# A change to a kernel

A Trainium2 kernel in raw Bass. Each change is traced through the code before it is run; then its result is given, and at the end why.

## The inputs

The reference program's inputs, by name, type and shape:

~~~text
x: float32 [8, 128, 128]
ctx_1024: float32 [8, 128, 128]
mask_Bx1xSxS2_if1: int32 [8, 1, 128, 128]
mask_BxSx1_ff1: float32 [8, 128, 1]
L0_xattn_Wv: float32 [128, 128]
L0_xattn_bv: float32 [128]
L0_xattn_Wk: float32 [128, 128]
L0_xattn_bk: float32 [128]
L0_xattn_Wq: float32 [128, 128]
L0_xattn_bq: float32 [128]
L0_xattn_Wo: float32 [128, 128]
L0_xattn_bo: float32 [128]
L0_xattn_rel_emb: float32 [128, 128]
L0_ffn_clip_x: float32 [1]
L0_ffn_clip_down: float32 [1]
L0_ffn_w_gate: float32 [352, 128]
L0_ffn_w_up: float32 [352, 128]
L0_ffn_w_down: float32 [128, 352]
L1_xattn_wq_w: float32 [128, 128]
L1_xattn_wq_b: float32 [128]
L1_xattn_wk_w: float32 [128, 128]
L1_xattn_wk_b: float32 [128]
L1_xattn_wv_w: float32 [128, 128]
L1_xattn_wv_b: float32 [128]
L1_xattn_wo_w: float32 [128, 128]
L1_xattn_wo_b: float32 [128]
L1_ffn_wqkv: float32 [2, 128, 1536]
L1_ffn_q_scale: float32 [2, 64]
L1_ffn_k_scale: float32 [2, 64]
L1_ffn_wo: float32 [2, 512, 128]
L1_ffn_ln_g: float32 [2, 128]
L1_ffn_ln_b: float32 [2, 128]
L1_ffn_w1: float32 [2, 128, 682]
L1_ffn_b1: float32 [2, 682]
L1_ffn_w2: float32 [2, 341, 128]
L1_ffn_b2: float32 [2, 128]
~~~

## The kernel

This version passes the check below. Parts that the changes do not touch are left out, as marked.

~~~python
from contextlib import ExitStack
import numpy as np
import concourse.bass as bass
from concourse import mybir
F32 = mybir.dt.float32
BF16 = mybir.dt.bfloat16
I32 = mybir.dt.int32
ALU = mybir.AluOpType
ACT = mybir.ActivationFunctionType
AX = mybir.AxisListType
P = 128
NB = 8
T = NB * P
H, D = 16, 8
G, HG = 2, 8
LH, LD = 8, 64
FT0 = (128, 128, 96)
I0 = sum(FT0)
FT1 = (128, 128, 85)
HID = sum(FT1)
QC = 8
NCH = P // QC
RING = 4
EPS = 1e-5
MASKED = -float(2 ** 66)
BANDED = -float(2 ** 100)
MAGIC = 12582912.0
QMAX = 127.0
SOFT = 1.0 / float(np.sqrt(np.float32(D)))
C_IDENT, C_SHIFT, C_BAND, C_ROWMASK, C_ROT, C_END = 0, 128, 256, 384, 392, 392 + 256
A_WQ, A_WK, A_WV, A_WO, A_BV, A_BO, A_BQK, A_REL, A_AM, A_END = 0, 256, 512, 640, 768, 896, 1024, 1028, 1028 + 512, 1548
Q_WG, Q_WU, Q_WD, Q_CLIP, Q_END = 0, 384, 768, 1120, 1122
F_QKV, F_WO, F_W1, F_W2, F_B1, F_B2, F_LN, F_SC, F_END = 0, 1536, 2048, 2730, 3114, 3120, 3248, 3250, 3250 + 128
def cross_attention_pack(wq, wk, wv, wo, bq, bk, bv, bo, rel=None, am=None):
    twice = lambda w: np.stack([w.reshape(P, G, 64)] * 2, 2).reshape(P, 256)
    col = lambda b: np.concatenate([b.reshape(G, 64).T] * 2, 0)
    row = lambda b: np.broadcast_to(b, (P, P))
    parts = [twice(wq), twice(wk), wv, wo, row(bv), row(bo), col(bq), col(bk)]
    if rel is not None:
        at = np.clip(np.clip(np.arange(256) - 127, -64, 64) + 64, 0, 127)
        ext = rel[at].T.reshape(G, 64, 256)
        parts += [np.concatenate([ext[g], ext[g]], 0) for g in range(G)] + [am]
    return np.ascontiguousarray(np.concatenate(parts, 1))
# ... lines 44 to 62 left out
def build(nc, x_d, ctxT_d, maskT_d, const_d, l0_d, ffn0_d, l1_d, f_d, out_d):
    with ExitStack() as stack:
        def sb(name, shape, dt=F32):
            return stack.enter_context(nc.sbuf_tensor(name, [P, *shape], dt))
        sems = {}
        def sem(name):
            if name not in sems:
                sems[name] = stack.enter_context(nc.semaphore(name))
            return sems[name]
        X = sb("X", [NB, P])
        Z = sb("Z", [NB, P])
        Y = sb("Y", [NB, P])
        ctxT = sb("ctxT", [T])
        YT = sb("YT", [T])
# ... lines 77 to 79 left out
        w_f = sb("w_f", [2, F_END])
        ident = const[:, C_IDENT:C_IDENT + P]
# ... lines 82 to 92 left out
        RSIZE = RING * 3 * NB * QC * HG
        ring = blk16[:, 0:RSIZE].rearrange("p (r b n q h) -> p r b n q h", r=RING, b=3, n=NB, q=QC)
        part1 = blk16[:, RSIZE:RSIZE + 3 * T].rearrange("p (b t) -> p b t", b=3)
        full = sb("full", [2 * G, T])
        rest = sb("rest", [T])
        V = sb("V", [NB, H, D + 1])
        St = sb("St", [2, 512])
        PT = sb("PT", [HG * NB * P])
        mneg = sb("mneg", [2, 4], BF16)
        O = sb("O", [NB, P])
        OT = sb("OT", [NB, P])
# ... lines 104 to 114 left out
        ones = sb("ones", [P])
# ... lines 116 to 131 left out
        m1 = sb("m1", [2, HG])
        lneg = sb("lneg", [2, LH], BF16)
        tabs = sb("tabs", [2, 2, 2, LD])
        ss = sb("ss", [2 * LH])
        lss = sb("lss", [2 * LH])
        lr0 = sb("lr0", [2 * LH])
        lnt = sb("lnt", [2, 2 * LH])
        lr = sb("lr", [2 * LH])
        lrec = sb("lrec", [LH])
        def view(base, at, *shape):
            size = int(np.prod(shape))
            names = "abcd"[:len(shape)]
            v = base[:, at:at + size]
            return v if len(shape) == 1 else v.rearrange(f"p ({' '.join(names)}) -> p {' '.join(names)}",
                                                         **dict(zip(names, shape)))
        big = PT[:, :]
        HID0 = view(big, 0, 3, T)
        hq = view(big, 3072, 1536).bitcast(BF16).rearrange("p (a b) -> p a b", a=3)
        xq = view(big, 4608, 512).bitcast(BF16)
        silu = view(big, 5120, 2, 512)
        S1 = view(big, 0, 2, T)
        P1 = view(big, 2048, 2, T)
        HG_ = view(big, 4096, 3, T)
        gelu = view(big, 7168, 2, 512)
        blkf = blk[:, :, :, :, :].rearrange("p a b c d -> p (a b c d)").bitcast(F32)
        qtmp = view(blkf, 0, 3, T)
        R = view(blkf, 0, 2, T)
        SQ = view(blkf, 4096, T)
        T2 = view(blkf, 5120, T)
        QT = view(blkf, 6144, 2, 4, P)
        KT = view(blkf, 7168, 2, 4, P)
        VL = view(blkf, 9216, 3, LH, LD + 1)
        LO = view(blkf, 10776, 2, 512)
        LOT = full[:, 0, 0:512].rearrange("p (a b) -> p a b", a=4)
        hT = full[:, 1, :].rearrange("p (n t) -> p n t", n=NB)
        ps = stack.enter_context(nc.psum_tensor("ps", [P, 8, 512], F32))
        block = stack.enter_context(nc.Block())
        @block.sync
        def _(sp):
            sp.dma_start(X[:, :, :], x_d).then_inc(sem("x_in"), 16)
            sp.dma_start(const[:, :], const_d).then_inc(sem("const_in"), 16)
            sp.dma_start(ctxT[:, :], ctxT_d).then_inc(sem("ctx_in"), 16)
            sp.dma_start(w_x[:, :], l0_d).then_inc(sem("l0_in"), 16)
            sp.dma_start(maskT, maskT_d).then_inc(sem("mask_in"), 16)
            sp.dma_start(w_f0[:, :], ffn0_d).then_inc(sem("ffn0_in"), 16)
            sp.dma_start(w_f[:, 0, :], f_d[0]).then_inc(sem("f_in"), 16)
            sp.dma_start(w_f[:, 1, :], f_d[1]).then_inc(sem("f_in"), 16)
            sp.wait_ge(sem("wq"), 7)
            sp.dma_start(w_x1, l1_d).then_inc(sem("l1_in"), 16)
            for h in range(2):
                sp.wait_ge(sem("result"), h + 1)
                sp.dma_start(out_d[:, 4 * h:4 * h + 4, :], Z[:, 4 * h:4 * h + 4, :]).then_inc(sem("stored"), 16)
            sp.wait_ge(sem("stored"), 32)
        @block.tensor
        def _(pe):
            mm, tr = nc.tensor.matmul, nc.tensor.transpose
            def add(out, l, r, start=False):
                return mm(out, l, r, start=start, stop=False, skip_group_check=True)
            def transpose_norm(k):
                for n in range(NB):
                    pe.wait_ge(sem("y"), NB * k + n + 1)
                    i = tr(ps[:, 6 + n // 4, (n % 4) * P:(n % 4 + 1) * P], Y[:, n, :], ident)
                    if n % 4 == 3:
                        i.then_inc(sem("yT_ps"), 1)
            def project(wx, w, src, g, which):
                for c in range(2):
                    i = mm(ps[:, 2 * which + c, :], wx[:, w + P * g:w + P * (g + 1)],
                           src[:, 512 * c:512 * (c + 1)], start=True, stop=True)
                i.then_inc(sem("proj_ps"), 1)
            def values(a):
                for n in range(NB):
                    i = mm(ps[:, 4 + n // 4, (n % 4) * P:(n % 4 + 1) * P], ctxT[:, P * n:P * (n + 1)],
                           (w_x, w_x1)[a][:, A_WV:A_WV + P], start=(n % 4 == 0), stop=True, skip_group_check=True)
                i.then_inc(sem("v_ps"), 1)
            def output_projection(a):
                for n in range(NB):
                    if n % 4 == 0:
                        pe.wait_ge(sem("o_norm"), 4 * a + 3 + n // 4)
                    i = tr(ps[:, n // 4, (n % 4) * P:(n % 4 + 1) * P], O[:, n, :], ident)
                    if n % 4 == 3:
                        i.then_inc(sem("oT_ps"), 1)
# ... lines 213 to 246 left out
            def turn_chunk(c):
                pe.wait_ge(sem("st_copied"), c + 1)
                if c >= 2:
                    pe.wait_ge(sem("chunk_max"), c - 1)
                for j in range(4):
                    i = tr(ps[:, 4 + c % 2, P * j:P * (j + 1)], St[:, c % 2, P * j:P * (j + 1)], ident)
                i.then_inc(sem("turned"), 1)
            def shift_chunk(c):
                pe.wait_ge(sem("chunk_max"), c + 1)
                for j in range(4):
                    i = add(ps[:, c % 4, P * j:P * (j + 1)],
                            mneg[:, c % 2, j:j + 1].to_broadcast([P, P]), negid_b[:, :])
                i.then_inc(sem("shifted"), 1)
# ... lines 260 to 303 left out
            i.then_inc(sem("wqT_ps"), 1)
            mm(ps[:, 3, 0:P], wsc[:, 6:7].to_broadcast([P, P]), ident, start=True, stop=True).then_inc(sem("sdrow_ps"), 1)
            transpose_norm(1)
            def spread_max(k):
                pe.wait_ge(sem("pmax"), k + 1)
                tr(ps[0:1, 5, 0:P], pmax[:, k:k + 1], ident).then_inc(sem("pmaxT"), 1)
                pe.wait_ge(sem("gmax"), k + 1)
                mm(ps[:, 5, P:P + 1], ones[0:1, :], gmax[0:1, k:k + 1], start=True, stop=True).then_inc(sem("spread"), 1)
            spread_max(0)
            pe.wait_ge(sem("wqT"), 2)
# ... lines 314 to 346 left out
                    pe.wait_ge(sem("blocks"), 1 + 2 * g + n // 4)
# ... lines 348 to 354 left out
            def turn1(u):
                pe.wait_ge(sem("exp1"), u + 1)
                if u == 0:
                    pe.wait_ge(sem("v"), 2)
                for c in range(2):
                    if u >= 1:
                        pe.wait_ge(sem("pt1"), 2 * (u - 1) + c + 1)
                    for j in range(4):
                        i = tr(ps[:, 4 + c, P * j:P * (j + 1)], S1[:, u % 2, P * (4 * c + j):P * (4 * c + j + 1)], ident)
                    i.then_inc(sem("turned1"), 1)
# ... lines 365 to 377 left out
            U = G * NB
# ... lines 379 to 386 left out
            def turn_z(l, h):
                for n in range(4 * h, 4 * h + 4):
                    pe.wait_ge(sem("z"), n + 1 if l == 0 else 2 * NB + h + 1)
                    i = tr(ps[:, 6 + h, (n % 4) * P:(n % 4 + 1) * P], Z[:, n, :], ident)
                i.then_inc(sem("zT_ps"), 1)
            def qkv(l, n):
                W, b = w_f[:, l, :], NB * l
                pe.wait_ge(sem("zT"), 2 * l + n // 4 + 1)
                if n >= 1:
                    pe.wait_ge(sem("qkv_read"), b + n)
                    pe.wait_ge(sem("rotated"), b + n)
                for c in range(3):
                    i = mm(ps[:, c, :], hT[:, n, :], W[:, F_QKV + 512 * c:F_QKV + 512 * (c + 1)], start=True, stop=True)
                i.then_inc(sem("qkv_ps"), 1)
            def turn_qk(l, n):
                b = NB * l
                pe.wait_ge(sem("rope"), b + n + 1)
                if n == 0:
                    pe.wait_ge(sem("zT"), 2 + l)
                elif n >= 2:
                    pe.wait_ge(sem("lo_norm"), b + n - 1)
                else:
                    pe.wait_ge(sem("kT"), b + n)
                for c in range(2):
                    for j in range(4):
                        i = tr(ps[:, 5 + c, P * j:P * (j + 1)], R[:, n % 2, P * (4 * c + j):P * (4 * c + j + 1)], ident)
                i.then_inc(sem("qkT_ps"), 1)
            def score(l, n):
                b = NB * l
                pe.wait_ge(sem("kT"), b + n + 1)
                if n >= 1:
                    pe.wait_ge(sem("lexp"), b + n)
                for c in range(2):
                    add(ps[:, 3 + c, :], ident_b[:, :],
                        band_b[:, :].rearrange("p (o k) -> p o k", o=1).to_broadcast([P, 4, P]), start=True)
                for h in range(LH):
                    d, j = 64 * (h % 2), h // 2
                    i = add(ps[:, 3 + h % 2, P * j:P * (j + 1)], QT[d:d + 64, n % 2, j, :], KT[d:d + 64, n % 2, j, :])
                i.then_inc(sem("lscores"), 1)
            def shift(l, n):
                pe.wait_ge(sem("lmax"), NB * l + n + 1)
                for c in range(2):
                    i = add(ps[:, 3 + c, :], ident_b[:, :],
                            lneg[:, n % 2, 4 * c:4 * c + 4].rearrange("p (h o) -> p h o", o=1).to_broadcast([P, 4, P]))
                i.then_inc(sem("lshifted"), 1)
            def turn_o(l, n):
                pe.wait_ge(sem("lo_norm"), NB * l + n + 1)
                if n >= 1:
                    pe.wait_ge(sem("z"), NB + 10 * l + n)
                else:
                    pe.wait_ge(sem("zT"), 2 * l + 2)
                for j in range(4):
                    i = tr(ps[:, 7, P * j:P * (j + 1)], LO[:, n % 2, P * j:P * (j + 1)], ident)
                i.then_inc(sem("loT_ps"), 1)
            def project_o(l, n):
                pe.wait_ge(sem("loT"), NB * l + n + 1)
                for j in range(4):
                    i = mm(ps[:, 7, 0:P], LOT[:, j, :], w_f[:, l, F_WO + P * j:F_WO + P * (j + 1)], start=(j == 0), stop=(j == 3))
                i.then_inc(sem("lwo_ps"), 1)
            def turn_p(l, n):
                b = NB * l
                pe.wait_ge(sem("lexp"), b + n + 1)
                if n + 1 < NB:
                    pe.wait_ge(sem("kT"), b + n + 2)
                for c in range(2):
                    for j in range(4):
                        i = tr(ps[:, 5 + c, P * j:P * (j + 1)], S1[:, n % 2, P * (4 * c + j):P * (4 * c + j + 1)], ident)
                    i.then_inc(sem("pT_ps"), 1)
            def weigh(l, n):
                b = NB * l
                pe.wait_ge(sem("qkv_read"), b + n + 1)
                for h in range(LH):
                    if h % 4 == 0:
                        pe.wait_ge(sem("p_turned"), 2 * (b + n) + h // 4 + 1)
                    s = 2 * (h % 4) + h // 4
                    i = mm(ps[:, 5 + h // 4, 65 * (h % 4):65 * (h % 4 + 1)], P1[:, n % 2, P * h:P * (h + 1)],
                           VL[:, n % 3, s, :], start=(h % 4 == 0), stop=True, skip_group_check=True)
                i.then_inc(sem("lo_ps"), 1)
            def shift_tokens(l, h):
                pe.wait_ge(sem("z"), NB + 10 * l + 4 * h + 4)
                if h == 0:
                    pe.wait_ge(sem("qkv_read"), NB * l + NB)
                else:
                    pe.wait_ge(sem("lexp"), NB * l + NB)
                mm(ps[:, 2 + h, 0:256].rearrange("p (n e) -> p n e", n=4), const[:, C_SHIFT:C_SHIFT + P],
                   Z[:, 4 * h:4 * h + 4, 64:128], start=True, stop=True).then_inc(sem("shift_ps"), 1)
            def turn_norm(l, h):
                for n in range(4 * h, 4 * h + 4):
                    pe.wait_ge(sem("y"), NB * (3 + l) + n + 1)
                    i = tr(ps[:, (2, 7)[h], (n % 4) * P:(n % 4 + 1) * P], Y[:, n, :], ident)
                i.then_inc(sem("yT_ps"), 1)
            unit_banks = ((0, 1), (3, 4), (0, 1), (3, 4), (5, 6), (3, 4))
            def hidden(l, u):
                W, c, t, r = w_f[:, l, :], u // 3, u % 3, FT1[u % 3]
                pe.wait_ge(sem("yT"), 6 + 2 * l + c + 1)
                if u == 0:
                    pe.wait_ge(sem("rotated"), NB * l + NB)
                    pe.wait_ge(sem("qkv_read"), NB * l + NB)
                elif u == 1:
                    pe.wait_ge(sem("lexp"), NB * l + NB)
                elif u != 4:
                    pe.wait_ge(sem("ghid"), 6 * l + u - 1)
                elif l == 0:
                    pe.wait_ge(sem("zT"), 3)
                for m in range(2):
                    i = mm(ps[0:r, unit_banks[u][m], :], W[:, F_W1 + HID * m + P * t:F_W1 + HID * m + P * t + r],
                           YT[:, 512 * c:512 * (c + 1)], start=True, stop=True)
                i.then_inc(sem("w1_ps"), 1)
            def down(l, h):
                W = w_f[:, l, :]
                pe.wait_ge(sem("ghid"), 6 * l + 3 * h + 3)
                for n in range(4 * h, 4 * h + 4):
                    for t, r in enumerate(FT1):
                        i = mm(ps[:, (2, 7)[h], (n % 4) * P:(n % 4 + 1) * P], HG_[0:r, t, P * n:P * (n + 1)],
                               W[0:r, F_W2 + P * t:F_W2 + P * (t + 1)], start=(n % 4 == 0 and t == 0), stop=(t == 2),
                               skip_group_check=True)
                i.then_inc(sem("w2_ps"), 1)
            turn_z(0, 0)
            turn_z(0, 1)
            pe.wait_ge(sem("f_in"), 32)
            qkv(0, 0)
            qkv(0, 1)
            turn_qk(0, 0)
            score(0, 0)
            for l in range(2):
                for n in range(NB):
                    shift(l, n)
                    if n == 7:
                        hidden(l, 0)
                    if n + 2 < NB:
                        qkv(l, n + 2)
                    if n + 1 < NB:
                        turn_qk(l, n + 1)
                    if n >= 1:
                        turn_o(l, n - 1)
                    turn_p(l, n)
                    if n >= 1:
                        project_o(l, n - 1)
                    if n + 1 < NB:
                        score(l, n + 1)
                    if n == 6:
                        turn_norm(l, 0)
                    if n == 7:
                        hidden(l, 1)
                    weigh(l, n)
                    if n == 5:
                        shift_tokens(l, 0)
                hidden(l, 2)
                turn_o(l, NB - 1)
                project_o(l, NB - 1)
                down(l, 0)
                shift_tokens(l, 1)
                if l == 0:
                    turn_z(1, 0)
                    qkv(1, 0)
                turn_norm(l, 1)
                hidden(l, 3)
                hidden(l, 4)
                if l == 0:
                    qkv(1, 1)
                hidden(l, 5)
                down(l, 1)
                if l == 0:
                    turn_qk(1, 0)
                    turn_z(1, 1)
                    score(1, 0)
        @block.vector
        def _(dve):
            v = nc.vector
            done = [0]
            def step(i):
                i.then_inc(sem("dve_steps"), 1)
                done[0] += 1
            def settle():
                dve.wait_ge(sem("dve_steps"), done[0])
            def norm(k, src, dst, name, lo=0, hi=NB):
# ... lines 563 to 567 left out
                settle()
                v.tensor_scalar(ve[:, lo:hi], mv[:, lo:hi, 1], EPS, None, ALU.add).then_inc(sem("ln_var"), 1)
                dve.wait_ge(sem("ln_var"), k + 1)
                dve.wait_ge(sem("ln_root"), k + 1)
                newton(ve[:, lo:hi], r0[:, lo:hi], nt[:, :, lo:hi], rstd[:, lo:hi])
                for n in range(lo, hi):
                    v.tensor_scalar(dst[:, n, :], src[:, n, :], mv[:, n, 0:1], rstd[:, n:n + 1],
                                    ALU.subtract, ALU.mult).then_inc(sem(name), 1)
            def newton(x, r, tmp, out):
                step(v.tensor_tensor(tmp[:, 0, :], r, r, ALU.mult))
                settle()
                step(v.scalar_tensor_tensor(tmp[:, 1, :], tmp[:, 0, :], -0.5, x, ALU.mult, ALU.mult))
                settle()
                step(v.scalar_tensor_tensor(out, tmp[:, 1, :], 1.5, r, ALU.add, ALU.mult))
                settle()
            def split_stationary(f, A, B, C):
# ... lines 584 to 597 left out
            def split_moving_step(f, g, k):
                p = (part, part1)[g][:, :, :]
                if k == 0:
                    step(v.tensor_copy(p[:, 0, :], f))
                elif k == 1:
                    step(v.tensor_tensor(rest[:, :], f, p[:, 0, :], ALU.subtract))
                elif k == 2:
                    step(v.tensor_copy(p[:, 1, :], rest[:, :]))
                elif k == 3:
                    step(v.tensor_tensor(p[:, 2, :], rest[:, :], p[:, 1, :], ALU.subtract))
                else:
                    step(v.tensor_copy(p[0:64, 2, :], p[0:64, 0, :]))
            def split_moving(f, g=0):
                for k in range(5):
                    split_moving_step(f, g, k)
                    settle()
            def set_ring(c):
                g, q = c // NCH, (c % NCH) * QC
                for b in range(3):
                    src = (part, part1)[g][:, b, :].rearrange("p (n t o) -> p n t o", n=NB, o=1)[:, :, q:q + QC, :]
                    keep = const[:, C_ROWMASK:C_ROWMASK + HG].rearrange("p (x y h) -> p x y h", x=1, y=1)
                    i = v.tensor_tensor(ring[:, c % RING, b, :, :, :], src.to_broadcast([P, NB, QC, HG]),
                                        keep.to_broadcast([P, NB, QC, HG]), ALU.mult)
                    if b < 2:
                        step(i)
                    else:
                        i.then_inc(sem("ring"), 1)
            def set_blocks(half, lo, hi):
                for k in range(lo, hi):
                    b, h = divmod(k, HG)
                    src = part[:, b, :].rearrange("p (n t) -> p n t", n=NB)
                    n, t = slice(4 * half, 4 * half + 4), slice(0, P)
                    i = v.tensor_scalar(blk[:, b, h, n, t], src[:, n, t],
                                        const[:, C_ROWMASK + h:C_ROWMASK + h + 1], None, ALU.mult)
                    if k < 3 * HG - 1:
                        step(i)
                    else:
                        i.then_inc(sem("blocks"), 1)
            def take_values(a):
                dve.wait_ge(sem("v_ps"), a + 1)
                for c in range(2):
                    i = v.tensor_tensor(V[:, 4 * c:4 * c + 4, :, 0:D],
                                        ps[:, 4 + c, :].rearrange("p (n h d) -> p n h d", n=4, h=H),
                                        (w_x, w_x1)[a][:, A_BV:A_BV + P].rearrange("p (o h d) -> p o h d", o=1, h=H)
                                        .to_broadcast([P, 4, H, D]), ALU.add)
                    if c == 0:
                        step(i)
                i.then_inc(sem("v"), 1)
            def divide(a, g, c):
                dve.wait_ge(sem("o_ps") if a == 0 else sem("weighed1"), 4 * g + 3 + c if a == 0 else 8 * g + 4 * c + 4)
                o = ps[:, 6 + c, 0:288].rearrange("p (n h d) -> p n h d", n=4, h=HG)
                r = rec[:, 4 * c:4 * c + 4, :]
# ... lines 650 to 655 left out
                v.tensor_tensor(O[:, 4 * c:4 * c + 4, 64 * g:64 * (g + 1)].rearrange("p n (h d) -> p n h d", h=HG),
                                o[:, :, :, 0:D], r.rearrange("p n (h o) -> p n h o", o=1).to_broadcast([P, 4, HG, D]),
                                ALU.mult).then_inc(sem("o_norm"), 1)
            def add_projection(a):
                dve.wait_ge(sem("bias_added"), a + 1)
                for c in range(2):
                    dve.wait_ge(sem("wo_ps"), 2 * a + c + 1)
                    x = X[:, 4 * c:4 * c + 4, :]
                    v.tensor_tensor(x, ps[:, 2 + c, :].rearrange("p (n e) -> p n e", n=4), x, ALU.add)\
                        .then_inc(sem("res_added"), 1)
                dve.wait_ge(sem("res_added"), 4 * a + 2)
            def quantise(src, inv, tmp, out, name=None):
                step(v.tensor_scalar(tmp, src, inv, MAGIC, ALU.mult, ALU.add))
                settle()
                step(v.tensor_scalar(tmp, tmp, MAGIC - QMAX - 1.0, MAGIC + QMAX, ALU.max, ALU.min))
                settle()
                i = v.tensor_scalar(out, tmp, MAGIC, None, ALU.subtract)
                i.then_inc(sem(name), 1) if name else step(i)
            def quantise_weight(k):
                if k == 0:
# ... lines 676 to 701 left out
            for g in range(G):
                dve.wait_ge(sem("proj"), g + 1)
                split_stationary(full[:, g, :], stA[:, g, :], stB[:, g, :], T).then_inc(sem("st_set"), 1)
            dve.wait_ge(sem("st_set"), 3)
            take_values(0)
# ... lines 707 to 739 left out
            dve.wait_ge(sem("y"), 2 * NB)
            v.tensor_reduce(pmax[:, 0:1], Y[:, :, :], AX.XY, ALU.max, apply_absolute_value=True).then_inc(sem("pmax"), 1)
            settle()
            step(v.reciprocal(sig[:, :], sig[:, :]))
            def activation_scale(k):
                dve.wait_ge(sem("pmaxT"), k + 1)
                v.tensor_reduce(gmax[0:1, k:k + 1], ps[0:1, 5, 0:P], AX.X, ALU.max).then_inc(sem("gmax"), 1)
                dve.wait_ge(sem("spread"), k + 1)
                settle()
                step(v.tensor_scalar(asc[:, k:k + 1], ps[:, 5, P:P + 1], sig[:, k:k + 1], 1.0 / QMAX, ALU.mult, ALU.mult))
                settle()
                step(v.reciprocal(ainv[:, k:k + 1], asc[:, k:k + 1]))
                settle()
            activation_scale(0)
            v.tensor_scalar(gusc[:, :], wsc[:, 0:6], asc[:, 0:1], None, ALU.mult).then_inc(sem("gu_scale"), 1)
            dve.wait_ge(sem("gu_scale"), 1)
            dve.wait_ge(sem("yT"), 4)
            quantise(YT[:, :], ainv[:, 0:1], qtmp[:, 0, :], xq, "xq")
            for u in range(6):
# ... lines 759 to 761 left out
                v.scalar_tensor_tensor(h, ps[0:r, 2 * (u % 2) + 1, :], gusc[0:r, 3 + t:4 + t], silu[0:r, u % 2, :],
                                       ALU.mult, ALU.mult).then_inc(sem("hid"), 1)
                dve.wait_ge(sem("hid"), u + 1)
                step(v.tensor_reduce(hmax[0:r, u:u + 1], h, AX.X, ALU.max, apply_absolute_value=True))
# ... lines 766 to 784 left out
            dve.wait_ge(sem("proj"), 7)
            split_stationary(full[:, 2, :], stA[:, 0, :], stB[:, 0, :], T).then_inc(sem("st_set"), 1)
            take_values(1)
            for u in range(G * NB):
# ... lines 789 to 800 left out
                    dve.wait_ge(sem("blocks"), 2)
# ... lines 802 to 806 left out
                if u == 5:
                    dve.wait_ge(sem("proj"), 8)
                    split_stationary(full[:, 3, :], stA[:, 1, :], stB[:, 1, :], T).then_inc(sem("st_set"), 1)
                if 8 <= u < 11:
                    if u == 8:
# ... lines 812 to 817 left out
            norm(3, X, Z, "z")
            heads = lambda t: t.rearrange("p (s h j) -> p s h j", s=2, h=LH)
            def rotate(l, n):
                b = NB * l
                dve.wait_ge(sem("squared"), b + n + 1)
                u = ps[:, 0:2, :].rearrange("p s (h j) -> p s h j", h=LH)
                tab = tabs[:, l, :, :, :].rearrange("p c s (o j) -> p c s o j", o=1)
                if l == 0 and n == 0:
                    dve.wait_ge(sem("tables"), 1)
                if n >= 2:
                    dve.wait_ge(sem("qkT_ps"), b + n - 1)
                step(v.tensor_tensor(heads(R[:, n % 2, :]), u, tab[:, 0].to_broadcast([P, 2, LH, LD]), ALU.mult))
                t2 = heads(T2)
                step(v.tensor_tensor(t2[:, :, :, 0:32], u[:, :, :, 32:64],
                                     tab[:, 1, :, :, 0:32].to_broadcast([P, 2, LH, 32]), ALU.mult))
                v.tensor_tensor(t2[:, :, :, 32:64], u[:, :, :, 0:32],
                                tab[:, 1, :, :, 32:64].to_broadcast([P, 2, LH, 32]), ALU.mult)\
                    .then_inc(sem("rotated"), 1)
                settle()
                dve.wait_ge(sem("rotated"), b + n + 1)
                step(v.tensor_tensor(R[:, n % 2, :], R[:, n % 2, :], T2, ALU.add))
                step(v.tensor_reduce(ss[:, :], SQ.rearrange("p (h j) -> p h j", j=LD), AX.X, ALU.add))
                settle()
                v.tensor_scalar(ss[:, :], ss[:, :], 1e-24, None, ALU.max).then_inc(sem("ss"), 1)
            def unit_norm(l, n):
                dve.wait_ge(sem("root"), NB * l + n + 1)
                newton(ss[:, :], lr0[:, :], lnt, lr[:, :])
                r = R[:, n % 2, :].rearrange("p (h j) -> p h j", j=LD)
                v.tensor_tensor(r, r, lr[:, :].rearrange("p (h o) -> p h o", o=1).to_broadcast([P, 2 * LH, LD]),
                                ALU.mult).then_inc(sem("rope"), 1)
            def largest(l, n):
                b = NB * l
                dve.wait_ge(sem("lscores"), b + n + 1)
                if n >= 2:
                    dve.wait_ge(sem("lshifted"), b + n - 1)
                v.tensor_reduce(lneg[:, n % 2, :], ps[:, 3:5, :].rearrange("p b (h k) -> p (b h) k", k=P),
                                AX.X, ALU.max, negate=True).then_inc(sem("lmax"), 1)
            def add_output(l, n):
                dve.wait_ge(sem("lwo_ps"), NB * l + n + 1)
                v.tensor_tensor(Z[:, n, :], ps[:, 7, 0:P], Z[:, n, :], ALU.add).then_inc(sem("z"), 1)
            def divide_output(l, n):
                b = NB * l
                dve.wait_ge(sem("lo_ps"), b + n + 1)
                o = ps[:, 5:7, 0:260].rearrange("p b (h d) -> p b h d", h=4)
                step(v.reciprocal(lrec[:, :].rearrange("p (b h) -> p b h", b=2), o[:, :, :, LD]))
                settle()
                if n >= 2:
                    dve.wait_ge(sem("loT_ps"), b + n - 1)
                v.tensor_tensor(LO[:, n % 2, :].rearrange("p (h b d) -> p b h d", b=2, h=4), o[:, :, :, 0:LD],
                                lrec[:, :].rearrange("p (b h o) -> p b h o", b=2, h=4).to_broadcast([P, 2, 4, LD]),
                                ALU.mult).then_inc(sem("lo_norm"), 1)
            unit_banks = ((0, 1), (3, 4), (0, 1), (3, 4), (5, 6), (3, 4))
            def gate(l, u):
                W, c, t, r = w_f[:, l, :], u // 3, u % 3, FT1[u % 3]
                dve.wait_ge(sem("gelu"), 6 * l + u + 1)
                v.scalar_tensor_tensor(HG_[0:r, t, 512 * c:512 * (c + 1)], ps[0:r, unit_banks[u][0], :],
                                       W[0:r, F_B1 + t:F_B1 + t + 1], gelu[0:r, u % 2, :],
                                       ALU.add, ALU.mult).then_inc(sem("ghid"), 1)
            def add_down(l, h):
                dve.wait_ge(sem("z_bias"), 2 * l + h + 1)
                dve.wait_ge(sem("w2_ps"), 2 * l + h + 1)
                z = Z[:, 4 * h:4 * h + 4, :]
                v.tensor_tensor(z, ps[:, (2, 7)[h], :].rearrange("p (n e) -> p n e", n=4), z, ALU.add)\
                    .then_inc(sem("z") if l == 0 else sem("result"), 1)
            def norm_half(l, h):
                dve.wait_ge(sem("halves"), 2 * l + h + 1)
                norm(4 + 2 * l + h, O, Y, "y", 4 * h, 4 * h + 4)
            rotate(0, 0)
            unit_norm(0, 0)
# ... lines 887 to 921 left out
        def _(act):
            a = nc.scalar.activation
            done = [0]
            def step(i):
                i.then_inc(sem("act_steps"), 1)
                done[0] += 1
            def settle():
                act.wait_ge(sem("act_steps"), done[0])
            def root(x, tmp, out, name):
                step(a(tmp, x, ACT.Ln))
                settle()
                a(out, tmp, ACT.Exp, scale=-0.5).then_inc(sem(name), 1)
            def norm_root(k):
                lo, hi = (0, NB) if k < 4 else (4 * (k % 2), 4 * (k % 2) + 4)
                act.wait_ge(sem("ln_var"), k + 1)
                root(ve[:, lo:hi], lnv[:, lo:hi], r0[:, lo:hi], "ln_root")
            def take_projection(k, w, slot, bank, bias, first=None):
                act.wait_ge(sem("proj_ps"), k + 1)
                src = ps[:, bank:bank + 2, :].rearrange("p b c -> p (b c)")
                if first is not None:
                    step(a(first, src, ACT.Identity, bias=w[:, bias:bias + 1]))
                a(full[:, slot, :], src, ACT.Identity, bias=w[:, bias:bias + 1]).then_inc(sem("proj"), 1)
            def take_norm(k, scale=1.0, bias=0.0):
                for c in range(2):
                    act.wait_ge(sem("yT_ps"), 2 * k + c + 1)
                    a(YT[:, 512 * c:512 * (c + 1)], ps[:, 6 + c, :], ACT.Identity, bias=bias, scale=scale)\
                        .then_inc(sem("yT"), 1)
            def take_output(k):
                for c in range(2):
                    act.wait_ge(sem("oT_ps"), 2 * k + c + 1)
                    a(OT[:, 4 * c:4 * c + 4, :], ps[:, c, :].rearrange("p (n e) -> p n e", n=4), ACT.Copy)\
                        .then_inc(sem("oT"), 1)
# ... lines 954 to 963 left out
            for i in range(G * NCH + 2):
                if i < G * NCH:
                    act.wait_ge(sem("scores"), i + 1)
                    if i >= 2:
                        act.wait_ge(sem("turned"), i - 1)
                    a(St[:, i % 2, :], ps[:, i % 4, :], ACT.Copy).then_inc(sem("st_copied"), 1)
                if i >= 2:
                    c, q = i - 2, (i - 2) % NCH * QC
# ... lines 972 to 982 left out
            for m in range(2):
                act.wait_ge(sem("wqT_ps"), m + 1)
                a(wqT[:, m, :], ps[:, m, 0:I0 // 2].bitcast(BF16), ACT.Copy).then_inc(sem("wqT"), 1)
            act.wait_ge(sem("wqT_ps"), 3)
            for t, r in enumerate(FT0):
                i = a(wdT[0:r, t, :], ps[0:r, 2, 64 * t:64 * (t + 1)].bitcast(BF16), ACT.Copy)
                i.then_inc(sem("wqT"), 1) if t == 2 else step(i)
            act.wait_ge(sem("sdrow_ps"), 1)
            a(sdrow[:, :], ps[:, 3, 0:P], ACT.Copy).then_inc(sem("wqT"), 1)
            take_norm(1)
            nc.scalar.preload_act_table(ACT.Silu)
# ... lines 994 to 1005 left out
            U = G * NB
            for u in range(U + 1):
# ... lines 1008 to 1010 left out
                if u >= 1:
                    w = u - 1
                    for c in range(2):
                        act.wait_ge(sem("turned1"), 2 * w + c + 1)
                        if w >= 2:
                            act.wait_ge(sem("weighed1"), w - 1)
                        a(P1[:, w % 2, 512 * c:512 * (c + 1)], ps[:, 4 + c, :], ACT.Copy).then_inc(sem("pt1"), 1)
            take_output(1)
            norm_root(3)
            act.wait_ge(sem("local_zeroed"), 1)
            def take_turned_z(l, h):
                act.wait_ge(sem("zT_ps"), 2 * l + h + 1)
                z = ps[:, 6 + h, :].rearrange("p (n t) -> p n t", n=4)
                step(a(hT[0:64, 4 * h:4 * h + 4, :], z[0:64], ACT.Copy))
                a(hT[64:128, 4 * h:4 * h + 4, 1:P], z[64:128, :, 0:P - 1], ACT.Copy).then_inc(sem("zT"), 1)
            def square(l, n):
                b = NB * l
                act.wait_ge(sem("qkv_ps"), b + n + 1)
                if b + n >= 1:
                    act.wait_ge(sem("ss"), b + n)
                a(SQ, ps[:, 0:2, :].rearrange("p b c -> p (b c)"), ACT.Square).then_inc(sem("squared"), 1)
            def take_v(l, n):
                if n >= 3:
                    act.wait_ge(sem("lo_ps"), NB * l + n - 2)
                a(VL[:, n % 3, :, 0:LD], ps[:, 2, :].rearrange("p (h d) -> p h d", h=LH), ACT.Copy)\
                    .then_inc(sem("qkv_read"), 1)
            def head_root(l, n):
                act.wait_ge(sem("ss"), NB * l + n + 1)
                root(ss[:, :], lss[:, :], lr0[:, :], "root")
            def take_turned_o(l, n):
                b = NB * l
                act.wait_ge(sem("loT_ps"), b + n + 1)
                if b + n >= 1:
                    act.wait_ge(sem("lwo_ps"), b + n)
                a(LOT, ps[:, 7, :].rearrange("p (j t) -> p j t", j=4), ACT.Copy).then_inc(sem("loT"), 1)
            def take_turned_qk(l, n):
                b = NB * l
                act.wait_ge(sem("qkT_ps"), b + n + 1)
                if n >= 2:
                    act.wait_ge(sem("lscores"), b + n - 1)
                step(a(QT[:, n % 2, :, :], ps[:, 5, :].rearrange("p (j t) -> p j t", j=4), ACT.Copy))
                a(KT[:, n % 2, :, :], ps[:, 6, :].rearrange("p (j k) -> p j k", j=4), ACT.Copy).then_inc(sem("kT"), 1)
            def exponential(l, n):
                b = NB * l
                act.wait_ge(sem("lshifted"), b + n + 1)
                if n >= 2:
                    act.wait_ge(sem("pT_ps"), 2 * (b + n - 1))
                a(S1[:, n % 2, :], ps[:, 3:5, :].rearrange("p b k -> p (b k)"), ACT.Exp).then_inc(sem("lexp"), 1)
            def take_turned_p(l, n):
                b = NB * l
                for c in range(2):
                    act.wait_ge(sem("pT_ps"), 2 * (b + n) + c + 1)
                    if n >= 2:
                        act.wait_ge(sem("lo_ps"), b + n - 1)
                    a(P1[:, n % 2, 512 * c:512 * (c + 1)], ps[:, 5 + c, :], ACT.Copy).then_inc(sem("p_turned"), 1)
            def take_halves(l, h):
                act.wait_ge(sem("z"), NB + 10 * l + 4 * h + 4)
                step(a(O[:, 4 * h:4 * h + 4, 0:64], Z[:, 4 * h:4 * h + 4, 0:64], ACT.Copy))
                settle()
                act.wait_ge(sem("shift_ps"), 2 * l + h + 1)
                a(O[:, 4 * h:4 * h + 4, 64:128], ps[:, 2 + h, 0:256].rearrange("p (n e) -> p n e", n=4), ACT.Copy)\
                    .then_inc(sem("halves"), 1)
            def take_half_norm(l, h):
                act.wait_ge(sem("yT_ps"), 6 + 2 * l + h + 1)
                a(YT[:, 512 * h:512 * (h + 1)], ps[:, (2, 7)[h], :], ACT.Identity, bias=w_f[:, l, F_LN + 1:F_LN + 2],
                  scale=w_f[:, l, F_LN:F_LN + 1]).then_inc(sem("yT"), 1)
            unit_banks = ((0, 1), (3, 4), (0, 1), (3, 4), (5, 6), (3, 4))
            def take_gelu(l, u):
                t, r = u % 3, FT1[u % 3]
                act.wait_ge(sem("w1_ps"), 6 * l + u + 1)
                if u >= 2:
                    act.wait_ge(sem("ghid"), 6 * l + u - 1)
                a(gelu[0:r, u % 2, :], ps[0:r, unit_banks[u][1], :], ACT.Gelu,
                  bias=w_f[0:r, l, F_B1 + 3 + t:F_B1 + 4 + t]).then_inc(sem("gelu"), 1)
            take_turned_z(0, 0)
            take_turned_z(0, 1)
            for n in range(2):
                square(0, n)
                take_v(0, n)
                head_root(0, n)
            take_turned_qk(0, 0)
            for l in range(2):
                for n in range(NB):
                    if n == 6:
                        take_halves(l, 0)
                    exponential(l, n)
                    if n + 2 < NB:
                        square(l, n + 2)
                    if n == 7:
                        nc.scalar.preload_act_table(ACT.Gelu)
                        take_gelu(l, 0)
                    if n + 1 < NB:
                        take_turned_qk(l, n + 1)
                    if n == 6:
                        norm_root(4 + 2 * l)
                    if n >= 1:
                        take_turned_o(l, n - 1)
                    if n + 2 < NB:
                        take_v(l, n + 2)
                    take_turned_p(l, n)
                    if n + 2 < NB:
                        head_root(l, n + 2)
                    if n == 6:
                        take_half_norm(l, 0)
                take_gelu(l, 1)
                take_gelu(l, 2)
                nc.scalar.preload_act_table_set(roots)
                take_turned_o(l, NB - 1)
                take_halves(l, 1)
                if l == 0:
                    take_turned_z(1, 0)
                norm_root(5 + 2 * l)
                nc.scalar.preload_act_table(ACT.Gelu)
                if l == 0:
                    square(1, 0)
                    take_v(1, 0)
                take_half_norm(l, 1)
                for u in range(3, 6):
                    take_gelu(l, u)
                if l == 0:
                    nc.scalar.preload_act_table_set(roots)
                    head_root(1, 0)
                    square(1, 1)
                    take_v(1, 1)
                    take_turned_qk(1, 0)
                    head_root(1, 1)
                    take_turned_z(1, 1)
        @block.gpsimd
        def _(pool):
            g_ = nc.gpsimd
            row = lambda t: t.rearrange("p (o e) -> p o e", o=1).to_broadcast([P, NB, P])
            def add_bias(k, w, y):
                pool.wait_ge(sem("y"), y)
                g_.tensor_tensor(X[:, :, :], X[:, :, :], row(w[:, A_BO:A_BO + P]), ALU.add).then_inc(sem("bias_added"), 1)
            pool.wait_ge(sem("mask_in"), 16)
            g_.tensor_scalar(pen_b[:, :, :].rearrange("p n q -> p (n q)"), maskT, 0, MASKED,
                             ALU.is_equal, ALU.mult).then_inc(sem("penalties"), 1)
            pool.wait_ge(sem("l0_in"), 16)
            add_bias(0, w_x, NB)
            pool.wait_ge(sem("f_in"), 32)
            pool.wait_ge(sem("const_in"), 16)
            rot = const[:, C_ROT:C_ROT + 256].rearrange("p (s c j) -> p c s j", s=2, c=2)
            for l in range(2):
                sc = w_f[:, l, F_SC:F_SC + P].rearrange("p (s j) -> p s j", s=2)
                g_.tensor_tensor(tabs[:, l, 0, :, :], rot[:, 0], sc, ALU.mult).then_inc(sem("pool_steps"), 1)
                for k in (0, 32):
                    i = g_.tensor_tensor(tabs[:, l, 1, :, k:k + 32], rot[:, 1, :, k:k + 32], sc[:, :, 32 - k:64 - k], ALU.mult)
                    i.then_inc(sem("tables") if l == 1 and k == 32 else sem("pool_steps"), 1)
            pool.wait_ge(sem("l1_in"), 16)
            add_bias(1, w_x1, 3 * NB)
            pool.wait_ge(sem("scores1"), G * NB)
            g_.memset(VL[:, :, :, LD:LD + 1], 1.0).then_inc(sem("pool_zeroed"), 1)
            pool.wait_ge(sem("blocks"), 4)
            pool.wait_ge(sem("pool_zeroed"), 1)
            g_.memset(hT[64:128, :, 0:1], 0.0).then_inc(sem("local_zeroed"), 1)
            bias_row = lambda t: t.rearrange("p (o e) -> p o e", o=1).to_broadcast([P, 4, P])
            for l in range(2):
                for h in range(2):
                    z, x = Z[:, 4 * h:4 * h + 4, :], X[:, 4 * h:4 * h + 4, :]
                    pool.wait_ge(sem("halves"), 2 * l + h + 1)
                    i = g_.tensor_tensor(z, z, bias_row(w_f[:, l, F_B2:F_B2 + P]), ALU.add)
                    if l == 1:
                        i.then_inc(sem("z_bias1"), 1)
                        pool.wait_ge(sem("z_bias1"), h + 1)
                        i = g_.tensor_tensor(z, z, x, ALU.add)
                    i.then_inc(sem("z_bias"), 1)
def kernel(**inputs):
    import concourse.bacc as bacc
    from concourse.bass_utils import run_bass_kernel_spmd
    i = {k: np.asarray(v) for k, v in inputs.items()}
    c = np.ascontiguousarray
    l0 = cross_attention_pack(
# ... lines 1183 to 1190 left out
    for l in range(2):
        p = {k: i["L1_ffn_" + k][l] for k in ("wqkv", "q_scale", "k_scale", "wo", "ln_g", "ln_b", "w1", "b1", "w2", "b2")}
        f.append(np.concatenate([
            p["wqkv"], tiles(p["wo"], 4), p["w1"], tiles(p["w2"], 3),
            tiles(p["b1"][:HID, None], 3), tiles(p["b1"][HID:, None], 3), np.broadcast_to(p["b2"], (P, P)),
            p["ln_g"][:, None], p["ln_b"][:, None],
            np.broadcast_to(np.concatenate([p["q_scale"], p["k_scale"]]), (P, P))], 1))
    arrays = {
# ... lines 1199 to 1203 left out
    args = [nc.dram_tensor(f"{k}_dram", a.shape, mybir.dt.from_np(a.dtype), kind="ExternalInput").ap()
            for k, a in arrays.items()]
    out = nc.dram_tensor("out_dram", (P, NB, P), F32, kind="ExternalOutput").ap()
# ... lines 1207 to 1210 left out
~~~

## The check

Each version is built for the chip and then run in the instruction-level simulator with its race detector on. The run must end, and the outputs must be finite and agree with the reference within bounds. A version can fail by a data race, a semaphore race, a deadlock, NaN or inf, wrong values, a read of memory that it has not written, or a refusal by the build. The simulator fills memory that was never written with NaN and refuses most reads of bytes that still belong to an earlier tile.

## Change 1, to the kernel above

~~~diff
--- before.py
+++ after.py
@@ -160,9 +160,9 @@
         T2 = view(blkf, 5120, T)
         QT = view(blkf, 6144, 2, 4, P)
         KT = view(blkf, 7168, 2, 4, P)
-        VL = view(blkf, 9216, 3, LH, LD + 1)
-        LO = view(blkf, 10776, 2, 512)
-        LOT = full[:, 0, 0:512].rearrange("p (a b) -> p a b", a=4)
+        VL = view(blkf, 9216, 3, LH, LD)
+        over = view(blkf, 10776, 512)
+        LOT = full[:, 0, :].rearrange("p (s a b) -> p s a b", s=2, a=4)
         hT = full[:, 1, :].rearrange("p (n t) -> p n t", n=NB)
         ps = stack.enter_context(nc.psum_tensor("ps", [P, 8, 512], F32))
         block = stack.enter_context(nc.Block())
@@ -429,19 +429,15 @@
                     i = add(ps[:, 3 + c, :], ident_b[:, :],
                             lneg[:, n % 2, 4 * c:4 * c + 4].rearrange("p (h o) -> p h o", o=1).to_broadcast([P, 4, P]))
                 i.then_inc(sem("lshifted"), 1)
-            def turn_o(l, n):
+            def project_o(l, n):
                 pe.wait_ge(sem("lo_norm"), NB * l + n + 1)
                 if n >= 1:
                     pe.wait_ge(sem("z"), NB + 10 * l + n)
                 else:
                     pe.wait_ge(sem("zT"), 2 * l + 2)
                 for j in range(4):
-                    i = tr(ps[:, 7, P * j:P * (j + 1)], LO[:, n % 2, P * j:P * (j + 1)], ident)
-                i.then_inc(sem("loT_ps"), 1)
-            def project_o(l, n):
-                pe.wait_ge(sem("loT"), NB * l + n + 1)
-                for j in range(4):
-                    i = mm(ps[:, 7, 0:P], LOT[:, j, :], w_f[:, l, F_WO + P * j:F_WO + P * (j + 1)], start=(j == 0), stop=(j == 3))
+                    i = mm(ps[:, 7, 0:P], LOT[:, n % 2, j, :], w_f[:, l, F_WO + P * j:F_WO + P * (j + 1)],
+                           start=(j == 0), stop=(j == 3))
                 i.then_inc(sem("lwo_ps"), 1)
             def turn_p(l, n):
                 b = NB * l
@@ -455,12 +451,17 @@
             def weigh(l, n):
                 b = NB * l
                 pe.wait_ge(sem("qkv_read"), b + n + 1)
+                pe.wait_ge(sem("p_turned"), 2 * (b + n) + 2)
                 for h in range(LH):
-                    if h % 4 == 0:
-                        pe.wait_ge(sem("p_turned"), 2 * (b + n) + h // 4 + 1)
-                    s = 2 * (h % 4) + h // 4
-                    i = mm(ps[:, 5 + h // 4, 65 * (h % 4):65 * (h % 4 + 1)], P1[:, n % 2, P * h:P * (h + 1)],
-                           VL[:, n % 3, s, :], start=(h % 4 == 0), stop=True, skip_group_check=True)
+                    d, j = LD * (h % 2), h // 2
+                    mm(ps[d:d + LD, 5, P * j:P * (j + 1)], VL[:, n % 3, h, :],
+                       P1[:, n % 2, P * (4 * (h % 2) + j):P * (4 * (h % 2) + j + 1)],
+                       start=(j == 0), stop=True, skip_group_check=True)
+                for h in range(LH):
+                    d, j = LD * (h % 2), h // 2
+                    i = mm(ps[d:d + LD, 6, P * j:P * (j + 1)], ones[:, 0:LD],
+                           P1[:, n % 2, P * (4 * (h % 2) + j):P * (4 * (h % 2) + j + 1)],
+                           start=(j == 0), stop=True, skip_group_check=True)
                 i.then_inc(sem("lo_ps"), 1)
             def shift_tokens(l, h):
                 pe.wait_ge(sem("z"), NB + 10 * l + 4 * h + 4)
@@ -518,10 +519,8 @@
                     if n + 1 < NB:
                         turn_qk(l, n + 1)
                     if n >= 1:
-                        turn_o(l, n - 1)
+                        project_o(l, n - 1)
                     turn_p(l, n)
-                    if n >= 1:
-                        project_o(l, n - 1)
                     if n + 1 < NB:
                         score(l, n + 1)
                     if n == 6:
@@ -532,7 +531,6 @@
                     if n == 5:
                         shift_tokens(l, 0)
                 hidden(l, 2)
-                turn_o(l, NB - 1)
                 project_o(l, NB - 1)
                 down(l, 0)
                 shift_tokens(l, 1)
@@ -858,14 +856,12 @@
             def divide_output(l, n):
                 b = NB * l
                 dve.wait_ge(sem("lo_ps"), b + n + 1)
-                o = ps[:, 5:7, 0:260].rearrange("p b (h d) -> p b h d", h=4)
-                step(v.reciprocal(lrec[:, :].rearrange("p (b h) -> p b h", b=2), o[:, :, :, LD]))
-                settle()
-                if n >= 2:
-                    dve.wait_ge(sem("loT_ps"), b + n - 1)
-                v.tensor_tensor(LO[:, n % 2, :].rearrange("p (h b d) -> p b h d", b=2, h=4), o[:, :, :, 0:LD],
-                                lrec[:, :].rearrange("p (b h o) -> p b h o", b=2, h=4).to_broadcast([P, 2, 4, LD]),
-                                ALU.mult).then_inc(sem("lo_norm"), 1)
+                step(v.reciprocal(over, ps[:, 6, :]))
+                settle()
+                if b + n >= 2:
+                    dve.wait_ge(sem("lwo_ps"), b + n - 1)
+                v.tensor_tensor(LOT[:, n % 2, :, :].rearrange("p a b -> p (a b)"), ps[:, 5, :], over, ALU.mult)\
+                    .then_inc(sem("lo_norm"), 1)
             unit_banks = ((0, 1), (3, 4), (0, 1), (3, 4), (5, 6), (3, 4))
             def gate(l, u):
                 W, c, t, r = w_f[:, l, :], u // 3, u % 3, FT1[u % 3]
@@ -1037,12 +1033,6 @@
             def head_root(l, n):
                 act.wait_ge(sem("ss"), NB * l + n + 1)
                 root(ss[:, :], lss[:, :], lr0[:, :], "root")
-            def take_turned_o(l, n):
-                b = NB * l
-                act.wait_ge(sem("loT_ps"), b + n + 1)
-                if b + n >= 1:
-                    act.wait_ge(sem("lwo_ps"), b + n)
-                a(LOT, ps[:, 7, :].rearrange("p (j t) -> p j t", j=4), ACT.Copy).then_inc(sem("loT"), 1)
             def take_turned_qk(l, n):
                 b = NB * l
                 act.wait_ge(sem("qkT_ps"), b + n + 1)
@@ -1103,8 +1093,6 @@
                         take_turned_qk(l, n + 1)
                     if n == 6:
                         norm_root(4 + 2 * l)
-                    if n >= 1:
-                        take_turned_o(l, n - 1)
                     if n + 2 < NB:
                         take_v(l, n + 2)
                     take_turned_p(l, n)
@@ -1115,7 +1103,6 @@
                 take_gelu(l, 1)
                 take_gelu(l, 2)
                 nc.scalar.preload_act_table_set(roots)
-                take_turned_o(l, NB - 1)
                 take_halves(l, 1)
                 if l == 0:
                     take_turned_z(1, 0)
@@ -1159,9 +1146,8 @@
             pool.wait_ge(sem("l1_in"), 16)
             add_bias(1, w_x1, 3 * NB)
             pool.wait_ge(sem("scores1"), G * NB)
-            g_.memset(VL[:, :, :, LD:LD + 1], 1.0).then_inc(sem("pool_zeroed"), 1)
             pool.wait_ge(sem("blocks"), 4)
-            pool.wait_ge(sem("pool_zeroed"), 1)
+            pool.wait_ge(sem("bias_added"), 2)
             g_.memset(hT[64:128, :, 0:1], 0.0).then_inc(sem("local_zeroed"), 1)
             bias_row = lambda t: t.rearrange("p (o e) -> p o e", o=1).to_broadcast([P, 4, P])
             for l in range(2):
~~~

### Trace

1. The hunks in order.
- Views: `VL` loses its ones column (3×8×64, floats 9216 to 10752 of `blkf`); `LO` becomes `over`, 512 floats at 10776; `LOT` becomes two slots over all of `full[:, 0, :]`.
- `turn_o` goes; `project_o` takes its waits (`lo_norm`, `z`, `zT`) and reads `LOT[:, n % 2]` into bank 7.
- `weigh`: one wait on `p_turned`; operands swapped; values to bank 5, sums to bank 6 via `ones[:, 0:LD]`, partitions `d:d+64`.
- PE order: `project_o(l, n - 1)` moves ahead of `turn_p`; last `turn_o` dropped.
- `divide_output`: reciprocal of bank 6 into `over`, product into `LOT`, wait on `lwo_ps`.
- `take_turned_o` and its two calls removed.
- Pool: `VL` memset and `pool_zeroed` removed, `bias_added >= 2` added.

2. Does the new `weigh` give the layout that `project_o` needs? `score` puts head h in bank `3 + h % 2`, column block `h // 2`, so S1 block index is `4 * (h % 2) + j`. `turn_p` and `take_turned_p` keep that index, so `P1` block `4 * (h % 2) + j` is head h as [key, query]. `VL[:, n % 3, h, :]` is [key, 64] for head h in natural order from bank 2. `lhsT.T @ rhs` gives [64, query] at partitions `64 * (h % 2)`, block j. For h = 5: d = 64, j = 2, P1 block 6, row 64 + i of block 2 is feature 128·2 + 64 + i = 64·5 + i. The old `LO` was "(h b d)" with s = 2·(h%4) + h//4, the same feature 64·s + i. The rows match `F_WO + P * j`.

3. Do the `start` flags leave stale sums? h = 0 (j = 0, partitions 0–63) and h = 1 (j = 0, partitions 64–127) carry `start=True`. The Trainium skill's PSUM page says `first_mm` clears the bits of the bank on the quadrants written only, so h = 1 leaves h = 0's quadrants alone. h = 2..7 write disjoint columns with clear bits and overwrite. Each block gets one matmul, with `start=True` or onto clear bits, so nothing accumulates on the transposes left there by `turn_p`. Bank 6 follows the same pattern. Both banks are fully covered: 4 blocks × 128 partitions.

4. Legality and writers. K = 128, M = 64, N = 128, all F32; the output starts at partition 0 or 64, a legal column tile, and all matmuls share one row tile. `reciprocal` and `tensor_tensor` each take one PSUM input. `ones` is declared [P, P]; its writer lies in lines left out. The printed use is `ones[0:1, :]` only, while the new matmul reads all 128 partitions. That writer cannot be seen and carries no weight in the verdict. `over` is written by the reciprocal, then `settle()`, then read. Row sums include exp of the row maximum, near 1, so the reciprocal is finite.

5. Are banks 5 and 6 free for `weigh`? The wait `p_turned >= 2 * (b + n) + 2` covers both ACT copies out of them: 2 for (0,0), 8 for (0,3), 32 for (1,7). Closed by that line.

6. Which waits left with the removed blocks? PE `turn_o`: `lo_norm`, `z`, `zT`, all kept in `project_o`. PE old `project_o`: `loT`. ACT `take_turned_o`: `loT_ps`, `lwo_ps`. DVE: `loT_ps`. Neither `loT` nor `loT_ps` is waited on any more, so no wait starves.

7. Who overwrites banks 5 and 6 after `weigh(l, n)`, and is `divide_output(l, n)` done by then? PE order in trip n+1: `shift`, `qkv`, `turn_qk(l, n + 2)`, `project_o(l, n)`, `turn_p(l, n + 1)`. `turn_qk(l, n + 2)` waits `lo_norm >= b + n + 1`: for n = 0 the wait is 1, for n = 5 it is b + 6. For n = 6, trip 7 has no `turn_qk`; `project_o(l, 6)` waits `lo_norm >= b + 7` and stands before `turn_p(l, 7)`. For n = 7, `project_o(l, 7)` waits b + 8 before `hidden(l, 4)` and `turn_z(1, 0)`. `lo_norm` rides on the product, which follows the settled reciprocal, so both banks are released.

8. `LOT` slots. `divide_output(l, n)` writes slot n % 2 after `lwo_ps >= b + n - 1`, the count after `project_o` of trip b + n − 2, the last reader of that slot: (0,2) waits 1, (1,0) waits 7, (1,7) waits 14. On PE that `project_o` precedes `weigh(l, n)`, so the wait is met and no cycle forms. The upper half of `full[:, 0, :]` is new to this phase; its attention uses are the same instructions that touch the lower half (`take_projection`, `split_stationary` and `split_moving` over the full slot), and they lie upstream of `norm(3, X, Z, "z")`. `over` between trips: `lo_ps >= b + n + 1` comes from `weigh(l, n)`, behind `project_o(l, n - 1)` and its `lo_norm` wait; the earlier read is finished.

9. Bank 7: did the ACT copy or the PE position order something? `project_o(l, n)` waits `z >= NB + 10 * l + n`, so `add_output(l, n - 1)` has read. For (0,0), `zT >= 2` covers `take_turned_z(0, 1)`. For (1,0), `zT >= 4` covers `take_turned_z(1, 1)`, which follows `turn_z(1, 1)` and its wait `z >= 18`, the `add_down(0, 1)` read. `turn_norm(l, 1)` writes bank 7 after `shift_tokens(l, 1)` waited `z >= NB + 10 * l + 8`. No other bank-7 user depended on `loT`.

10. Does the earlier `project_o` block PE in a cycle? It needs `lo_norm` of trip n − 1 and `z` of trip n − 2, the waits that `turn_o` held at this very position. `lwo_ps` now arrives sooner. The DVE call order is left out, but each DVE wait is met no later than before, and ACT only loses waits.

11. Did ACT's lost waits guard a later ACT access? `take_v` keeps `lo_ps >= NB * l + n - 2` for n ≥ 3, and `qkv_ps` through the preceding `square`. `take_v(1, 0)` and `(1, 1)` follow `qkv(1, ·)`, which PE issues after `weigh(0, 7)`; matmuls complete in program order by the TensorE page. `take_turned_p` keeps `pT_ps` and `lo_ps`; `take_halves` keeps `z` and `shift_ps`.

12. Pool. The first `VL` write into `blkf` is now ACT's `take_v(0, 0)`, after `local_zeroed`, which still follows `scores1 >= 16`. `bias_added >= 2` is met by the pool's own second `add_bias`; two increments exist, issued in order. The `hT` memset keeps `blocks >= 4`. Nothing reads a ones column of `VL` any more.

13. Weighing. No fault follows from the printed lines. The riskiest new access is the overwrite of banks 5 and 6 by `turn_p(l, 7)` against the two DVE reads, closed by `pe.wait_ge(sem("lo_norm"), NB * l + n + 1)` in the moved `project_o`. The open item is the unseen writer of `ones`. The forecast is a pass.

Verdict before the run: it passes the check (chance of passing: 77 in 100).

### Result

The version passed the check. It also gave the right result on a Trainium2 chip.

## Why change 1 passed

A near version failed with a data race:

~~~text
RaceCondition: Serialization hazard (Pool instruction with Q7 core 4 writing SBUF partitions 64-79 then Pool instruction with Q7 core 0 writing SBUF partitions 64-79): the earlier instruction is Pool instruction #14 and engine Pool is only synchronized with Pool instructions through #7 when the current instruction issues; two Q7 cores both reading, or both writing, the same 16 SBUF partitions at the same time can corrupt data and hang the Pool engine (seen on trn2 hardware). Make the Pool engine wait for the earlier instruction's completion before it issues the current one.
Earlier instruction:
[cut]
~~~

From that version to this one:

~~~diff
--- before.py
+++ after.py
@@ -453,10 +453,14 @@
                 pe.wait_ge(sem("qkv_read"), b + n + 1)
                 pe.wait_ge(sem("p_turned"), 2 * (b + n) + 2)
-                for bank, weights in ((5, VL[:, n % 3, :, :]), (6, None)):
-                    for h in range(LH):
-                        d, j = LD * (h % 2), h // 2
-                        i = mm(ps[d:d + LD, bank, P * j:P * (j + 1)], ones[:, 0:LD] if weights is None else weights[:, h, :],
-                               P1[:, n % 2, P * (4 * (h % 2) + j):P * (4 * (h % 2) + j + 1)],
-                               start=(j == 0), stop=True, skip_group_check=True)
+                for h in range(LH):
+                    d, j = LD * (h % 2), h // 2
+                    mm(ps[d:d + LD, 5, P * j:P * (j + 1)], VL[:, n % 3, h, :],
+                       P1[:, n % 2, P * (4 * (h % 2) + j):P * (4 * (h % 2) + j + 1)],
+                       start=(j == 0), stop=True, skip_group_check=True)
+                for h in range(LH):
+                    d, j = LD * (h % 2), h // 2
+                    i = mm(ps[d:d + LD, 6, P * j:P * (j + 1)], ones[:, 0:LD],
+                           P1[:, n % 2, P * (4 * (h % 2) + j):P * (4 * (h % 2) + j + 1)],
+                           start=(j == 0), stop=True, skip_group_check=True)
                 i.then_inc(sem("lo_ps"), 1)
             def shift_tokens(l, h):
@@ -1144,4 +1148,5 @@
             pool.wait_ge(sem("scores1"), G * NB)
             pool.wait_ge(sem("blocks"), 4)
+            pool.wait_ge(sem("bias_added"), 2)
             g_.memset(hT[64:128, :, 0:1], 0.0).then_inc(sem("local_zeroed"), 1)
             bias_row = lambda t: t.rearrange("p (o e) -> p o e", o=1).to_broadcast([P, 4, P])
~~~

The weak spot is the Pool queue. `g_.memset(hT[64:128, :, 0:1], 0.0)` starts at partition 64, and Q7 cores count from the operand's start partition, so core 0 writes partitions 64-79. The Pool instruction before it, `add_bias(1, w_x1, 3 * NB)`, writes `X[:, :, :]` from partition 0, where core 4 writes those partitions.

The deciding rule comes from the message: two cores writing the same 16 partitions at once can corrupt data and hang Pool, so the earlier instruction must complete first. Here `X` and `hT` are different tensors, and the rule still applied. The Trainium skill's "GPSIMD Engine Reference" adds that consecutive Pool instructions are no barrier between cores.

In the original kernel, `pool.wait_ge(sem("pool_zeroed"), 1)` gave that barrier: Pool waited for the `VL` memset, issued after the bias add. The change removes both lines and adds `pool.wait_ge(sem("bias_added"), 2)`. That count is reached only when the second `add_bias` completes.

The near version lacked this wait and failed with core 4, then core 0, writing partitions 64-79, with Pool synchronized only through #7. The printed part of the message names neither instruction. The `hT` memset is the only Pool write that starts at partition 64, so it is the core 0 write. The second bias add is the Pool instruction just before it and stands seven instructions after the first bias add, which matches #14 and #7. The other hunk, in `weigh`, issues the same matmuls in the same order, so the wait is the only difference in behaviour. The near version on a chip: not run.

The trace in hindsight. Steps 5, 7, 8 and 9 carried the forecast, and their semaphore counts recompute. Step 12 reached the deciding line but tested only that `bias_added >= 2` can be met; it never asked what the removed `pool_zeroed` wait had ordered, and step 6 omitted that wait from its list. Step 13 therefore ranked banks 5 and 6 as riskiest and missed the two-core hazard on partitions 64-79. Steps 4, 8 and 10 rested on left-out lines: the writer of `ones`, the earlier uses of `full[:, 0, :]`, and the DVE call order. The pass and the correct chip result settle those doubts for this run.

To carry over. When a change removes a Pool instruction together with Pool's wait on it, check whether the next Pool write starts at a different partition from the Pool write now before it. If so, confirm that Pool still waits for that earlier write's completion between them, even when the two write different tensors.
